# A change to a kernel

A Trainium2 kernel in Tile for eight cores. Each change is traced through the code before it is run; then its result is given, and at the end why.

## The kernel

This version passes the check below. Lines that stand in the diff are not repeated here, as marked.

~~~python
# ... lines 1 to 3 stand in the diff
F32 = mybir.dt.float32
BF = mybir.dt.bfloat16
FP16 = mybir.dt.float16
AF = mybir.ActivationFunctionType
OP = mybir.AluOpType
AX = mybir.AxisListType
EPS = 1e-5
E = 8
def input_shard_spec():
    ax = ("core_a", "core_b", "hbm")
    return {"L0_attn_x": (ax, None, None), "L0_c": (ax, None)}
def _tables():
    t = np.arange(256)
    f = np.arange(128)
    ang = 2 * np.pi * np.outer(t, f) / 256.0
    cf = np.zeros((256, 256), np.float64)
    cf[:, :128] = np.cos(ang)
    cf[:, 128:] = -np.sin(ang)
    cf[:, 128] = np.cos(np.pi * t)
    cf = cf.reshape(128, 512)
    ga, gb, gs = np.cos(ang).T.copy(), np.cos(ang).T.copy(), np.sin(ang).T.copy()
    ga[0] = 0.5
    gb[0] = 0.5 * np.cos(np.pi * t)
    g = np.concatenate([ga, gs, -gs, gb], axis=1)
    hi = np.arange(128)
# ... lines 29 to 56 stand in the diff
            for j in range(2):
                cc.wait_inc(cc.sems[j], 16, acquire=[every[j][:]])
# ... lines 59 to 71 stand in the diff
    Y.dma_start(out=wmod[:], in_=I["wmod"][:, :])
    wqk = cp.tile([128, 256], BF, name="wqk")
    Y.dma_start(out=wqk[:, 0:128], in_=I["attn_Wq"][:, :])
    Y.dma_start(out=wqk[:, 128:256], in_=I["attn_Wk"][:, :])
    brow = cp.tile([1, 3, 128], BF, name="brow")
    for i, k in enumerate(("attn_bq", "attn_bk")):
        P_.dma_start(out=brow[:, i, :], in_=I[k][None, :])
# ... lines 79 to 84 stand in the diff
    wvo = cp.tile([128, 256], BF, name="wvo")
    Y.dma_start(out=wvo[:, 0:128], in_=I["attn_Wv"][:, :])
    g1r = cp.tile([E, 512], BF, name="g1r")
    Y.dma_start(out=g1r[:], in_=I["ffn_g1"][:, :])
    w2 = cp.tile([128, E, 4, 128], BF, name="w2")
# ... lines 90 to 96 stand in the diff
    brr = cp.tile([1, E], BF, name="brr")
    rows2 = cp.tile([E, 3, 128], BF, name="rows2")
    def ldw(h, which):
        es = slice(4 * h, 4 * h + 4)
        if which == 2:
            Y.dma_start(out=w2[:, es, :, :], in_=I["ffn_W2"][es].rearrange("e (p c) d -> p e c d", c=4))
        else:
            Y.dma_start(out=w1[:, es, :], in_=I["ffn_W1"][es].rearrange("e d f -> d e f"))
# ... lines 105 to 111 stand in the diff
    Y.dma_start(out=wr[:], in_=I["ffn_Wr"][:, :])
    Y.dma_start(out=brr[:], in_=I["ffn_br"][None, :])
    ldw(1, 2)
    Y.dma_start(out=brow[:, 2, :], in_=I["attn_bo"][None, :])
    ldw(1, 1)
    for i, k in enumerate(("ffn_b2", "ffn_g2", "ffn_be2")):
        Y.dma_start(out=rows2[:, i, :], in_=I[k][:, :])
    ones = cp.tile([128, 128], BF, name="ones")
    V.memset(ones[:], 1.0)
    epst = cp.tile([128, 1], F32, name="epst")
    V.memset(epst[:], EPS)
    e0 = cp.tile([1, 128], BF, name="e0")
    V.memset(e0[:], 0.0)
# ... lines 125 to 130 stand in the diff
        t = rp.tile([128, 16], F32, name="lnv")
        tv = t[:, 0:var.free_size()]
        S.activation(tv, var, AF.Ln, bias=epst[:])
# ... lines 134 to 140 stand in the diff
            mm_(t[:], ones[:], ones[:], start=True, stop=True)
    with tc.psum_pool(name="psA", bufs=1) as pa:
        warm(30, pa, "w")
        xn = wp.tile([128, 2, 128], FP16, name="xn")
        st = wp.tile([128, 2, 6], F32, name="st")
        mv = wp.tile([128, 2, 2], F32, name="mv")
        rs = wp.tile([128, 2], F32, name="rs")
        for j in range(2):
            V.bn_stats(st[:, j, :], x[:, j, :])
        for j in range(2):
            V.bn_aggr(mv[:, j, :], st[:, j, :])
        rstd(rs[:], mv[:, :, 1])
        ex = wp.tile([128, 1], F32, name="ex")
        S.activation(ex[:], ccol[:], AF.Exp, scale=-1.0)
        for j in range(2):
            V.tensor_scalar(xn[:, j, :], x[:, j, :], mv[:, j, 0:1], rs[:, j:j + 1], OP.subtract, OP.mult)
        V.tensor_scalar_add(ex[:], ex[:], 1.0)
        V.reciprocal(ex[:], ex[:])
        sil = wp.tile([128, 1], BF, name="sil")
        V.tensor_mul(sil[:], ex[:], ccol[:])
        ph = pa.tile([128, 256], F32, name="ph")
        for j in range(2):
            mm_(ph[:], xn[:, j, :], cft[:, j, :], start=j == 0, stop=j == 1)
        pm = pa.tile([128, 6], F32, name="pm")
        for i, s in enumerate((1, 0, 3, 4, 2, 5)):
# ... lines 166 to 181 stand in the diff
        S.copy(ks[:], pq[:, :, 128:256])
        P = wp.tile([128, 4, 128], BF, name="P")
        for a in range(2):
            V.tensor_tensor(P[:, 2 * a:2 * a + 2, :], pq[:, a, None, 0:128].broadcast_to([128, 2, 128]), ks[:], OP.mult)
# ... lines 186 to 226 stand in the diff
    cb1 = wp.tile([128, 1], F32, name="cb1")
    P_.tensor_scalar(cb1[:], cb, 1.0, None, OP.add)
    wb = wp.tile([128, 1], F32, name="wb")
    P_.tensor_tensor(wb[:], sb, cb1[:], OP.subtract)
    P_.tensor_scalar(wb[:], wb[:], 1.0 / 128, None, OP.mult)
    gr, gp, gn = mcol[:, 4:6], wp.tile([128, 2], F32, name="gp"), wp.tile([128, 2], F32, name="gn")
    ge = wp.tile([128, 2], F32, name="ge")
    P_.tensor_scalar(gp[:], gr, 0.25, None, OP.max)
    P_.tensor_scalar(gn[:], gr, -0.25, None, OP.min)
    P_.tensor_scalar(ge[:], gr, 0.0, None, OP.is_ge)
# ... lines 237 to 250 stand in the diff
    for j in range(2):
        mm_(p8[:], xn[:, j, :], rep[j], start=j == 0, stop=j == 1)
    h8 = wp.tile([128, 128], BF, name="h8")
    S.activation(h8[:], p8[:], AF.Identity, scale=ca1[:], bias=sa)
    pt = pB.tile([128, 2, 4, E], F32, name="pt", tag="pt")
    for i, t in enumerate((g1r, be1r)):
        for c in range(4):
            mm_(pt[:, i, c, :], t[:, c:512:4], eyeb[0:E, 0:E], start=True, stop=True)
    pgb = pB.tile([128, 2, 128], F32, name="pgb", tag="pgb")
    pv = pB.tile([128, 128], F32, name="pv", tag="pv")
    bT = wp.tile([128, 2, 4, E], F32, name="bT")
    S.copy(bT[:, 0], pt[:, 0])
    mm_(pv[:], wvo[:, 0:128], h8[:], start=True, stop=True)
    for i in range(2):
        mm_(pgb[:, i, :], ones[:], dgg[:, i, :], start=True, stop=True)
    gab = wp.tile([128, 2, 128], F32, name="gab")
# ... lines 267 to 274 stand in the diff
    bog = wp.tile([1, 128], BF, name="bog")
    g2r = wp.tile([E, 2, 128], BF, name="g2r")
    wrx = cp.tile([128, E], F32, name="wrx")
    wrc = cp.tile([128, E], F32, name="wrc")
    wrf = cp.tile([128, E], F32, name="wrf")
    brf = cp.tile([1, E], F32, name="brf")
    brB = cp.tile([128, E], F32, name="brB")
    Cm = cp.tile([128, 128], F32, name="Cm")
    sbB = cp.tile([128, 128], F32, name="sbB")
    crow = wp.tile([E, 128], BF, name="crow")
    ssum = wp.tile([128, 1], F32, name="ssum")
    scr = wp.tile([128, 256], FP16, name="scr")
    rsum = wp.tile([128, 1], F32, name="rsum")
# ... lines 288 to 359 stand in the diff
        xT = pd.tile([128, 2, 128], F32, name="xT", tag="A", bufs=2)
        for j in range(2):
            mm_(x1T[:, j, :], x[:, j, :], eyeb[:], start=j == 0, stop=False, skip_group_check=True)
            mm_(x1T[:, j, :], bog[:], ones[0:1, :], start=False, stop=False, skip_group_check=True)
        for j in range(2):
            mm_(xT[:, j, :], ones[0:1, :], ones[0:1, :], start=j == 0, stop=False, skip_group_check=True)
        for j in range(2):
            mm_(px[:, j, :], ws[:, j:256:2], M[:], start=False, stop=False, skip_group_check=True)
        for j in range(2):
            mm_(x1T[:, j, :], M[:], ws[:, j:256:2], start=False, stop=j == 1, skip_group_check=True)
        warm(24, pd, "A", 2)
        st2 = wp.tile([128, 2, 6], F32, name="st2")
        mv2 = wp.tile([128, 2, 2], F32, name="mv2")
        rs2 = wp.tile([128, 2], F32, name="rs2")
        xh = wp.tile([128, 2, 128], FP16, name="xh")
        for j in range(2):
            V.bn_stats(st2[:, j, :], px[:, j, :])
        for j in range(2):
            V.bn_aggr(mv2[:, j, :], st2[:, j, :])
        x1f = wp.tile([128, 2, 128], F32, name="x1f")
        S.copy(x1f[:], x1T[:])
        rstd(rs2[:], mv2[:, :, 1])
        h2T = wp.tile([128, 2, 128], BF, name="h2T")
        for j in range(2):
            V.tensor_scalar(xh[:, j, :], px[:, j, :], mv2[:, j, 0:1], rs2[:, j:j + 1], OP.subtract, OP.mult)
            mm_(xT[:, j, :], xh[:, j, :], eyeh, start=False, stop=j == 1, skip_group_check=True)
        S.copy(h2T[:, 0, :], xT[:, 0, :])
        V.tensor_copy(h2T[:, 1, :], xT[:, 1, :])
# ... lines 388 to 394 stand in the diff
        lgt = wp.tile([128, 2, 2], F32, name="lgt")
        gt = wp.tile([128, 2, 2], F32, name="gt")
        gm = wp.tile([128, 2, E], BF, name="gm")
        gm1 = wp.tile([128, 2, E], F32, name="gm1")
        gm2 = wp.tile([128, 2, E], F32, name="gm2")
        mT = wp.tile([E, 4, 128], BF, name="mT")
        gT = wp.tile([E, 2, 128], BF, name="gT")
        g2s = wp.tile([128, 4, 128], BF, name="g2s")
        box = {}
        def pl_():
            box["pl"] = pl = pd.tile([128, 2, E], F32, name="pl", tag="Z")
            for j in range(2):
                mm_(pl[:, j, :], x1f[:, j, :], wrf[:], start=True, stop=True)
        vq, aq = [], []
        def vtiny(n=1):
            for _ in range(n):
                if vq:
                    vq.pop(0)()
        for j in range(2):
            vq.append(lambda j=j: V.scalar_tensor_tensor(lg[:, j, :], box["pl"][:, j, :], rs2[:, j:j + 1], brB[:], OP.mult, OP.add))
        for j in range(2):
            vq.append(lambda j=j: V.max(top[:, j, :], lg[:, j, :]))
        vq.append(lambda: V.tensor_sub(dl[:], top[:, :, 1], top[:, :, 0]))
# ... lines 418 to 423 stand in the diff
            S.activation(lgt[:, 0, :], l1[:], AF.Copy, scale=-1.0)
        def gates2():
            S.activation(gt[:].rearrange("p k j -> p (k j)"), lgt[:].rearrange("p k j -> p (k j)"), AF.Exp)
        def gates3():
            P_.tensor_tensor(gm1[:], m[:, 0], gt[:, 0, :, None].broadcast_to([128, 2, E]), OP.mult)
            P_.tensor_tensor(gm2[:], m[:, 1], gt[:, 1, :, None].broadcast_to([128, 2, E]), OP.mult)
            P_.tensor_tensor(gm[:], gm1[:], gm2[:], OP.add)
        def masksT():
# ... lines 432 to 438 stand in the diff
            for i in range(4):
                mm_(psel[:, i, :], mT[:, i, :], g2r[:, 0, :], start=True, stop=True)
            S.copy(g2s[:], psel[:])
        def gatesT():
            pgT = pd.tile([E, 2, 128], F32, name="pgT", tag="Z")
            for j in range(2):
                mm_(pgT[:, j, :], gm[:, j, :], eyeb[:], start=True, stop=True)
            S.copy(gT[:], pgT[:])
        def zstart():
# ... lines 448 to 586 stand in the diff
        z = wp.tile([128, 2, 2, 128], BF, name="z")
        sz = wp.tile([128, 2, 2, 6], F32, name="sz")
        mz = wp.tile([128, 2, 2, 2], F32, name="mz")
        lz = wp.tile([128, 2, 2], F32, name="lz")
        rz = wp.tile([128, 2, 2], F32, name="rz")
        w = wp.tile([128, 2, 2, 128], BF, name="wz")
        acc = wp.tile([128, 2, 128], F32, name="acc")
        for j in range(2):
            S.activation(z[:, j], Zv[:, :, j, :], AF.Relu)
        def stats(j):
            for k in range(2):
                V.bn_stats(sz[:, j, k, :], z[:, j, k, :])
            for k in range(2):
                V.bn_aggr(mz[:, j, k, :], sz[:, j, k, :])
        def rzs(j):
            S.activation(lz[:, j], mz[:, j, :, 1], AF.Ln, bias=epst[:])
            for k in range(2):
                S.activation(rz[:, j, k:k + 1], lz[:, j, k:k + 1], AF.Exp, scale=-0.5, bias=lgt[:, k, j:j + 1])
        def ws_(j):
            for k in range(2):
                V.scalar_tensor_tensor(w[:, j, k, :], z[:, j, k, :], mz[:, j, k, 0:1], g2v[:, k, j, :], OP.subtract, OP.mult)
        def fin(j):
            V.scalar_tensor_tensor(acc[:, j, :], w[:, j, 0, :], rz[:, j, 0:1], px[:, j, :], OP.mult, OP.add)
            V.scalar_tensor_tensor(mine[j][:], w[:, j, 1, :], rz[:, j, 1:2], acc[:, j, :], OP.mult, OP.add)
        stats(0)
        rzs(0)
        ws_(0)
        stats(1)
        rzs(1)
        fin(0)
        ws_(1)
        fin(1)
    pg_.__exit__(None, None, None)
~~~

## The check

Each version is built for the chip and then run in the instruction-level simulator with its race detector on. The run must end, and the outputs must be finite and agree with the reference within bounds. A version can fail by a data race, a semaphore race, a deadlock, NaN or inf, wrong values, a read of memory that it has not written, or a refusal by the build. The simulator fills memory that was never written with NaN and refuses most reads of bytes that still belong to an earlier tile. Tile gives a tile its slot at its first write; tiles of one tag take their slots in the order in which the code first writes them, while other ready work may be reordered; a deadlock over slots is found when the kernel is built. The race detector takes semaphore waits and drains, with what follows from them, as order. Queue order serves between TensorE's matmuls and transposes, except in the row-tile case below; on another engine it does not order a compute instruction's write after an earlier compute instruction's read, whatever the distance. It also counts as data races, when nothing orders them, two engines on one PSUM bank and 32-partition quadrant, reads included; two matmuls from different row tiles of one tiling mode into one bank and quadrant; and two Pool instructions in which different Q7 cores both read or both write the same 16 partitions, the cores being counted from each operand's start partition. A wait on an engine's compute instruction covers its earlier compute instructions. Most reads of SBUF or PSUM bytes last written under another tensor's name are refused, padding included.

## Change 1, to the kernel above

~~~diff
--- before.py
+++ after.py
@@ -1,3 +1,4 @@
+import ml_dtypes
 import numpy as np
 import concourse.bass as bass
 from concourse import mybir
@@ -29,28 +30,30 @@
     rep = [(2 * hi[:, None] + j == (hi % 8)[None, :]) for j in range(2)]
     mask = (hi // 8)[:, None] == (hi // 8)[None, :]
     c1 = cf.astype(np.float16)
-    c2 = g.astype(np.float16)
+    c2 = (g / 128).astype(np.float16)
     sel = np.zeros((128, 8, 128))
     for e in range(8):
         sel[e, e, :] = 1.0 / 128
+    bf = ml_dtypes.bfloat16
     c3 = np.concatenate([rep[0], rep[1], mask, np.eye(128)], axis=1).astype(np.float16)
-    return c1, c2, c3, sel[:8].reshape(8, 1024).astype(np.float16)
+    return c1, c2, c3, sel[:8].reshape(8, 1024).astype(bf), np.eye(128).astype(bf)
 def kernel(tc, ins, outs):
     nc = tc.nc
     I = {k.replace("L0_", ""): v for k, v in ins.items()}
     out = outs[0]
-    c1np, c2np, c3np, selnp = _tables()
+    c1np, c2np, c3np, selnp, eyenp = _tables()
     c1d = nc.inline_tensor(c1np, name="tab_dft")
     c2d = nc.inline_tensor(c2np, name="tab_idft")
     c3d = nc.inline_tensor(c3np, name="tab_sel")
     c4d = nc.inline_tensor(selnp, name="tab_row")
+    c5d = nc.inline_tensor(eyenp, name="tab_eye")
     nc.scalar.preload_act_table_set("natural_log_exp_and_others")
     with tc.sbuf_pool(name="const", bufs=1) as cp, tc.sbuf_pool(name="work", bufs=1) as wp, \
             tc.sbuf_pool(name="rot", bufs=3) as rp, tc.sbuf_pool(name="ex", bufs=1) as xp:
         mine = [xp.tile([128, 128], BF, name=f"mine{j}") for j in range(2)]
         every = [xp.tile([128, 8, 128], BF, name=f"every{j}") for j in range(2)]
         with tc.manual_schedule():
-            _body(tc, nc, I, c1d, c2d, c3d, c4d, cp, wp, rp, mine)
+            _body(tc, nc, I, c1d, c2d, c3d, c4d, c5d, cp, wp, rp, mine)
         with tc.collective(replica_groups=[list(range(8))], shared_outs=[every[0][:], every[1][:]], sems=2) as cc:
             for j in range(2):
                 cc.remote_dma_broadcast_einops(every[j][:], mine[j][:], remote_sem=cc.sems[j], repeat="R p f -> S p R f")
@@ -59,13 +62,13 @@
         ov = out[:, :, :].rearrange("r (p j) d -> p r j d", j=2)
         for j in range(2):
             nc.sync.dma_start(out=ov[:, :, j, :], in_=every[j][:])
-def _body(tc, nc, I, c1d, c2d, c3d, c4d, cp, wp, rp, mine):
+def _body(tc, nc, I, c1d, c2d, c3d, c4d, c5d, cp, wp, rp, mine):
     V, S, P_, T, Y = nc.vector, nc.scalar, nc.gpsimd, nc.tensor, nc.sync
     mm_ = T.matmul
     x = cp.tile([128, 2, 128], BF, name="x")
     Y.dma_start(out=x[:], in_=I["attn_x"][0].rearrange("(p j) d -> p j d", p=128))
     ccol = cp.tile([128, 1], BF, name="ccol")
-    P_.dma_start(out=ccol[:], in_=I["c"][0:1, :].rearrange("o k -> k o"))
+    Y.dma_start(out=ccol[:], in_=I["c"][0:1, :].rearrange("o k -> k o"))
     wmod = cp.tile([128, 768], BF, name="wmod")
     cft = cp.tile([128, 2, 256], FP16, name="cft")
     Y.dma_start(out=cft[:], in_=c1d[:, :].rearrange("p (j k) -> p j k", j=2))
@@ -79,6 +82,8 @@
     G = cp.tile([128, 4, 256], FP16, name="G")
     Y.dma_start(out=G[:], in_=c2d[:, :].rearrange("p (i t) -> p i t", i=4))
     c3 = cp.tile([128, 512], FP16, name="c3")
+    eyeb = cp.tile([128, 128], BF, name="eyeb")
+    Y.dma_start(out=eyeb[:], in_=c5d[:, :])
     Y.dma_start(out=c3[:], in_=c3d[:, :])
     rep = [c3[:, 0:128], c3[:, 128:256]]
     mask, eyeh = c3[:, 256:384], c3[:, 384:512]
@@ -90,7 +95,6 @@
     w1 = cp.tile([128, E, 512], BF, name="w1")
     be1r = cp.tile([E, 512], BF, name="be1r")
     b1r = cp.tile([E, 512], BF, name="b1r")
-    selt = cp.tile([E, E, 128], FP16, name="selt")
     selb = cp.tile([E, E, 128], BF, name="selb")
     bvc = cp.tile([128, 1], BF, name="bvc")
     wr = cp.tile([128, E], BF, name="wr")
@@ -105,7 +109,7 @@
     ldw(0, 2)
     Y.dma_start(out=be1r[:], in_=I["ffn_be1"][:, :])
     Y.dma_start(out=b1r[:], in_=I["ffn_b1"][:, :])
-    Y.dma_start(out=selt[:], in_=c4d[:, :].rearrange("e (a b) -> e a b", a=E))
+    Y.dma_start(out=selb[:], in_=c4d[:, :].rearrange("e (a b) -> e a b", a=E))
     Y.dma_start(out=wvo[:, 128:256], in_=I["attn_Wo"][:, :])
     ldw(0, 1)
     Y.dma_start(out=bvc[:], in_=I["attn_bv"][:, None])
@@ -125,6 +129,8 @@
     V.memset(e0[:, 0:1], 256.0)
     osc = cp.tile([128, 128], BF, name="osc")
     V.memset(osc[:], 1.0 / 512)
+    saT = cp.tile([128, 128], BF, name="saT")
+    V.memset(saT[:], 0.0)
     onesf = cp.tile([1, 128], F32, name="onesf")
     V.memset(onesf[:], 1.0)
     def rstd(dst, var, p=-0.5):
@@ -134,7 +140,9 @@
         S.activation(dst, tv, AF.Exp, scale=p)
     pg_ = tc.psum_pool(name="psG", bufs=1)
     pG = pg_.__enter__()
-    px = pG.tile([128, 2, 128], F32, name="px")
+    pxs = pG.tile([128, 512], F32, name="pxs")
+    px = pxs[:, 0:256].rearrange("p (j d) -> p j d", j=2)
+    ps2 = pxs[:, 256:272].rearrange("p (e j) -> p e j", e=E)
     def warm(n, pool, tag, bufs=1):
         t = pool.tile([128, 128], F32, name="warm", tag=tag, bufs=bufs)
         for _ in range(n):
@@ -166,16 +174,15 @@
             mm_(pm[:, i:i + 1], wmod[:, s * 128:(s + 1) * 128], sil[:], start=True, stop=True)
         ca1 = wp.tile([128, 1], F32, name="ca1")
         V.tensor_scalar_add(ca1[:], pm[:, 0:1], 1.0)
-        sa256 = wp.tile([128, 1], F32, name="sa256")
-        V.tensor_scalar(sa256[:], pm[:, 1:2], 256.0, None, OP.mult)
+        V.tensor_scalar(saT[:, 0:1], pm[:, 1:2], 256.0, None, OP.mult)
         hf = wp.tile([128, 256], FP16, name="hf")
-        S.activation(hf[:, 1:256], ph[:, 1:256], AF.Copy, scale=ca1[:])
-        V.tensor_scalar(hf[:, 0:1], ph[:, 0:1], ca1[:], sa256[:], OP.mult, OP.add)
+        S.activation(hf[:], ph[:], AF.Copy, scale=ca1[:])
         mcol = wp.tile([128, 6], F32, name="mcol")
         V.tensor_copy(mcol[:], pm[:])
         sa, sb, cb = mcol[:, 1:2], mcol[:, 2:3], mcol[:, 3:4]
         pq = pa.tile([128, 2, 256], F32, name="pq")
         mm_(pq[:, 0, :], e0[:], brow[:, 0:2, :].rearrange("o a b -> o (a b)"), start=True, stop=False)
+        mm_(pq[:, 0, :], saT[:], wqk[:], start=False, stop=False)
         mm_(pq[:, 0, :], hf[:, 0:128], wqk[:], start=False, stop=True)
         mm_(pq[:, 1, :], hf[:, 128:256], wqk[:], start=True, stop=True)
         ks = wp.tile([128, 2, 128], F32, name="ks")
@@ -186,41 +193,55 @@
         pc = pa.tile([128, 256], F32, name="pc")
         for i in range(4):
             mm_(pc[:], P[:, i, :], G[:, i, :], start=i == 0, stop=i == 3)
-        mx = wp.tile([128, 1], F32, name="mx")
-        V.reduce_max(mx[:], pc[:], axis=AX.X)
         nmx = wp.tile([128, 1], F32, name="nmx")
-        V.tensor_scalar(nmx[:], mx[:], -1.0 / 128, None, OP.mult)
+        V.reduce_max(nmx[:], pc[:], axis=AX.X, negate=True)
         sb_ = [wp.tile([128, 256], FP16, name=f"s{i}") for i in range(3)]
-        S.activation(sb_[0][:], pc[:], AF.Exp, bias=nmx[:], scale=1.0 / 128)
-    cur, nxt = sb_[0], sb_[1]
-    rows, cols = 1, 256
-    first = True
-    def swap():
-        nonlocal cur, nxt, first
-        cur, nxt = nxt, (sb_[2] if first else cur)
-        first = False
-    while cols > 1:
-        half = cols // 2
-        a = cur[:].rearrange("p (r c) -> p r c", c=cols)
-        o = nxt[:].rearrange("p (r c) -> p r c", c=half)
-        Lh = a[:, :, 0:half]
-        Rh = a[:, ::-1, half:cols]
-        V.tensor_tensor(o[:, 0:rows, :], Lh, Rh, OP.max)
-        V.tensor_tensor(o[:, rows:2 * rows, :], Lh, Rh, OP.min)
-        swap()
-        d = rows // 2
-        while d >= 1:
-            w = d * half
-            a = cur[:].rearrange("p (g s w) -> p g s w", s=2, w=w)
-            o = nxt[:].rearrange("p (g s w) -> p g s w", s=2, w=w)
-            V.tensor_tensor(o[:, :, 0, :], a[:, :, 0, :], a[:, :, 1, :], OP.max)
-            V.tensor_tensor(o[:, :, 1, :], a[:, :, 0, :], a[:, :, 1, :], OP.min)
-            swap()
-            d //= 2
-        rows, cols = rows * 2, half
-    ws = cur
+        S.activation(sb_[0][:], pc[:], AF.Exp, bias=nmx[:])
     w1e = cp.tile([128, E, 512], BF, name="w1e")
     w2e = cp.tile([128, E, 4, 129], BF, name="w2e")
+    w2s = cp.tile([128, E, 4, 128], BF, name="w2s")
+    mean = wp.tile([128, E, 128], BF, name="mean")
+    def sort():
+        cur, nxt = sb_[0], sb_[1]
+        rows, cols = 1, 256
+        first = True
+        def swap():
+            nonlocal cur, nxt, first
+            cur, nxt = nxt, (sb_[2] if first else cur)
+            first = False
+        n = 0
+        fill = [(e, c) for e in range(6) for c in range(4)]
+        def gap():
+            nonlocal n
+            n += 1
+            if n >= 11 and fill:
+                e, c = fill.pop(0)
+                V.tensor_tensor(w2e[:, e, c, 0:128], w2s[:, e, c, :], mean[:, e, :], OP.subtract)
+        while cols > 1:
+            half = cols // 2
+            a = cur[:].rearrange("p (r c) -> p r c", c=cols)
+            o = nxt[:].rearrange("p (r c) -> p r c", c=half)
+            Lh = a[:, :, 0:half]
+            Rh = a[:, ::-1, half:cols]
+            V.tensor_tensor(o[:, 0:rows, :], Lh, Rh, OP.max)
+            V.tensor_tensor(o[:, rows:2 * rows, :], Lh, Rh, OP.min)
+            gap()
+            swap()
+            d = rows // 2
+            while d >= 1:
+                w = d * half
+                a = cur[:].rearrange("p (g s w) -> p g s w", s=2, w=w)
+                o = nxt[:].rearrange("p (g s w) -> p g s w", s=2, w=w)
+                V.tensor_tensor(o[:, :, 0, :], a[:, :, 0, :], a[:, :, 1, :], OP.max)
+                V.tensor_tensor(o[:, :, 1, :], a[:, :, 0, :], a[:, :, 1, :], OP.min)
+                gap()
+                swap()
+                d //= 2
+            rows, cols = rows * 2, half
+        while fill:
+            e, c = fill.pop(0)
+            V.tensor_tensor(w2e[:, e, c, 0:128], w2s[:, e, c, :], mean[:, e, :], OP.subtract)
+        return cur
     P_.memset(w2e[:, :, :, 128:129], 1.0 / 512)
     bd = wp.tile([128, E, 4, E], BF, name="bd")
     P_.memset(bd[:], 0.0)
@@ -237,14 +258,11 @@
     P_.tensor_tensor(gp[:], gp[:], gn[:], OP.subtract)
     P_.tensor_tensor(gp[:], gp[:], ge[:], OP.mult)
     P_.tensor_tensor(gp[:], gp[:], gn[:], OP.add)
-    eyeb = cp.tile([128, 128], BF, name="eyeb")
-    P_.tensor_copy(eyeb[:], eyeh)
     dgg = wp.tile([128, 2, 128], BF, name="dgg")
     for i in range(2):
         P_.tensor_scalar(dgg[:, i, :], eyeb[:], gp[:, i:i + 1], None, OP.mult)
     Lm = wp.tile([128, 128], BF, name="Lm")
     P_.tensor_scalar(Lm[:], eyeb[:], cb1[:], wb[:], OP.mult, OP.add)
-    P_.tensor_copy(selb[:], selt[:])
     psB = tc.psum_pool(name="psB", bufs=1)
     pB = psB.__enter__()
     p8 = pB.tile([128, 128], F32, name="p8", tag="pv")
@@ -267,8 +285,6 @@
     S.copy(gab[:], pgb[:])
     S.copy(bT[:, 1], pt[:, 1])
     bvf = wp.tile([128, 1], F32, name="bvf")
-    w2s = cp.tile([128, E, 4, 128], BF, name="w2s")
-    nmean = wp.tile([128, E, 128], BF, name="nmean")
     vf = wp.tile([128, 128], F32, name="vf")
     vb = wp.tile([128, 128], BF, name="vb")
     wog = wp.tile([128, 128], BF, name="wog")
@@ -288,72 +304,92 @@
     lsum = wp.tile([128, 1], F32, name="lsum")
     M = wp.tile([128, 128], BF, name="M")
     pcr = pB.tile([E, 128], F32, name="pcr")
-    def scale_g1(e):
+    def scale_pool(e):
         P_.tensor_tensor(w2s[:, e], w2[:, e], bT[:, 0, :, e, None].broadcast_to([128, 4, 128]), OP.mult)
-    def prep(e):
-        pw = pB.tile([128, 512], F32, name="pw", tag="pw", bufs=2)
+    def scale_act(e):
+        for c in range(4):
+            S.activation(w2s[:, e, c, :], w2[:, e, c, :], AF.Copy, scale=bT[:, 0, c, e:e + 1])
+    pws = {}
+    def pw1(e):
+        pws[e] = pw = pB.tile([128, 512], F32, name="pw", tag="pw", bufs=2)
         mm_(pw[:], Lm[:], w1[:, e, :], start=True, stop=False)
         mm_(pw[:], selb[:, e, :], b1r[:], start=False, stop=True)
-        pmn = pB.tile([128, 128], F32, name="pmn", tag="pmn")
+    def pmean(e):
+        pws[8 + e] = pmn = pB.tile([128, 128], F32, name="pmn", tag="pmn")
         for c in range(4):
             mm_(pmn[:], osc[:], w2s[:, e, c, :], start=c == 0, stop=c == 3)
-        S.copy(w1e[:, e, :], pw[:])
-        S.activation(nmean[:, e, :], pmn[:], AF.Copy, scale=-1.0)
-        pw2 = pB.tile([128, 4, 128], F32, name="pw2", tag="pw", bufs=2)
-        mm_(pw2[:], eyeb[:], w2s[:, e], start=True, stop=False)
-        mm_(pw2[:], eyeb[:], nmean[:, e, None, :].broadcast_to([128, 4, 128]), start=False, stop=True)
-        S.copy(w2e[:, e, :, 0:128], pw2[:])
-    scale_g1(0)
+        S.copy(mean[:, e, :], pmn[:])
+    def ew1(e):
+        S.copy(w1e[:, e, :], pws[e][:])
+    scale_pool(0)
     P_.tensor_copy(bvf[:], bvc[:])
+    pw1(0)
+    scale_act(1)
+    pmean(0)
+    pw1(1)
+    ew1(0)
     S.activation(vf[:], pv[:], AF.Identity, bias=bvf[:])
-    S.activation(scr[:], sb_[0][:], AF.Copy, accum_out=ssum[:])
-    S.activation(lsum[:], ssum[:], AF.Ln)
-    S.activation(rsum[:], lsum[:], AF.Exp, scale=-1.0)
-    prep(0)
-    scale_g1(1)
+    scale_pool(2)
     P_.tensor_tensor(vb[:], vf[:], mask, OP.mult)
     P_.tensor_tensor(wog[:], wvo[:, 128:256], gab[:, 0], OP.mult)
-    for e in range(4):
-        P_.tensor_copy(bd[:, e, :, e], bT[:, 1, :, e])
-    prep(1)
-    scale_g1(2)
-    pM = pB.tile([128, 128], F32, name="pM", tag="pv")
-    mm_(pM[:], vb[:], wog[:], start=True, stop=True)
-    S.activation(M[:], pM[:], AF.Copy, scale=rsum[:])
-    for e in range(4, 8):
-        P_.tensor_copy(bd[:, e, :, e], bT[:, 1, :, e])
-    prep(2)
-    scale_g1(3)
+    scale_pool(4)
     P_.tensor_copy(wrx[:], wr[:])
     P_.tensor_scalar(wrc[:], wr[:], cb1[:], None, OP.mult)
     P_.tensor_scalar(Cm[:], eyeh, -1.0 / 128, None, OP.add)
     P_.tensor_copy(sbB[:], sb.broadcast_to([128, 128]))
     P_.tensor_copy(brf[:], brr[:])
-    prep(3)
-    scale_g1(4)
+    scale_pool(6)
+    for e in range(8):
+        P_.tensor_copy(bd[:, e, :, e], bT[:, 1, :, e])
+    P_.tensor_tensor(bog[:], brow[:, 2, :], gab[0:1, 0], OP.mult)
+    P_.tensor_tensor(g2r[:], rows2[:, 1:3, :], gab[0:E, None, 1].broadcast_to([E, 2, 128]), OP.mult)
+    ew1(1)
+    pmean(1)
+    pw1(2)
+    pmean(2)
+    S.activation(scr[:], sb_[0][:], AF.Copy, accum_out=ssum[:])
+    S.activation(lsum[:], ssum[:], AF.Ln)
+    S.activation(rsum[:], lsum[:], AF.Exp, scale=-1.0)
+    ew1(2)
+    scale_act(3)
+    pw1(3)
+    pM = pB.tile([128, 128], F32, name="pM", tag="pv")
+    mm_(pM[:], vb[:], wog[:], start=True, stop=True)
+    pmean(3)
+    S.activation(M[:], pM[:], AF.Copy, scale=rsum[:])
+    ew1(3)
+    pmean(4)
+    pw1(4)
+    scale_act(5)
     pr = pB.tile([128, 2, E], F32, name="pr", tag="pt")
     mm_(pr[:, 0, :], Cm[:], wrc[:], start=True, stop=True)
     mm_(pr[:, 1, :], sbB[:], wrx[:], start=True, stop=False)
     mm_(pr[:, 1, :], onesf[:], brf[:], start=False, stop=True)
+    ew1(4)
+    pmean(5)
+    pw1(5)
     S.copy(wrf[:], pr[:, 0])
     S.copy(brB[:], pr[:, 1])
-    prep(4)
-    P_.tensor_tensor(bog[:], brow[:, 2, :], gab[0:1, 0], OP.mult)
-    scale_g1(5)
-    prep(5)
-    scale_g1(6)
-    prep(6)
-    scale_g1(7)
-    P_.tensor_tensor(g2r[:], rows2[:, 1:3, :], gab[0:E, None, 1].broadcast_to([E, 2, 128]), OP.mult)
+    ew1(5)
+    pmean(6)
+    pw1(6)
+    scale_act(7)
+    ew1(6)
+    pmean(7)
+    pw1(7)
+    ew1(7)
     for j in range(2):
         mm_(px[:, j, :], eyeb[:], x[:, j, :], start=j == 0, stop=False, skip_group_check=True)
         mm_(px[:, j, :], ones[0:1, :], bog[:], start=False, stop=False, skip_group_check=True)
-    prep(7)
+    for e in (6, 7):
+        P_.tensor_tensor(w2e[:, e, :, 0:128], w2s[:, e], mean[:, e, None, :].broadcast_to([128, 4, 128]), OP.subtract)
     mm_(pcr[:], eyeb[0:E, 0:E], rows2[:, 0, :], start=True, stop=False)
     for e in range(E):
         for c in range(4):
             mm_(pcr[:], bd[:, e, c, :], w2[:, e, c, :], start=False, stop=e == E - 1 and c == 3)
     S.copy(crow[:], pcr[:])
+    warm(40, pB, "pgb")
+    ws = sort()
     psB.__exit__(None, None, None)
     with tc.psum_pool(name="psD", bufs=1) as pd:
         x1T = pd.tile([128, 2, 128], F32, name="x1T", tag="Z")
@@ -388,7 +424,8 @@
         h2 = h2T[:].rearrange("p j t -> p (j t)")
         lg = wp.tile([128, 2, E], F32, name="lg")
         top = wp.tile([128, 2, E], F32, name="top")
-        m = wp.tile([128, 2, 2, E], BF, name="m")
+        m = wp.tile([128, 2, 2, E], F32, name="m")
+        mb = wp.tile([128, 2, 2, E], BF, name="mb")
         dl = wp.tile([128, 2], F32, name="dl")
         el = wp.tile([128, 2], F32, name="el")
         l1 = wp.tile([128, 2], F32, name="l1")
@@ -418,6 +455,7 @@
         vq.append(lambda: V.tensor_tensor(m[:, 0], lg[:], top[:, :, 0:1].broadcast_to([128, 2, E]), OP.is_equal))
         vq.append(lambda: V.tensor_tensor(m[:, 1], lg[:], top[:, :, 1:2].broadcast_to([128, 2, E]), OP.is_ge))
         vq.append(lambda: V.tensor_tensor(m[:, 1], m[:, 1], m[:, 0], OP.subtract))
+        vq.append(lambda: V.tensor_copy(mb[:], m[:]))
         def gates():
             S.activation(el[:], dl[:], AF.Exp)
             S.activation(l1[:], el[:], AF.Ln, bias=1.0)
@@ -432,7 +470,7 @@
             pmT = pd.tile([E, 4, 128], F32, name="pmT", tag="Z")
             for k in range(2):
                 for j in range(2):
-                    mm_(pmT[:, 2 * k + j, :], m[:, k, j, :], eyeb[:], start=True, stop=True)
+                    mm_(pmT[:, 2 * k + j, :], mb[:, k, j, :], eyeb[:], start=True, stop=True)
             S.copy(mT[:], pmT[:])
         def selg2():
             psel = pd.tile([128, 4, 128], F32, name="psel", tag="Z")
@@ -448,139 +486,146 @@
             box["Z"] = Z = pd.tile([128, 4, 128], F32, name="Z", tag="Z")
             for i in range(4):
                 mm_(Z[:, i, :], mT[:, i, :], crow[:], start=i == 0, stop=False, skip_group_check=True)
-        mm = wp.tile([128, E, 2, 2], F32, name="mm")
+        mm = wp.tile([128, E, 2], F32, name="mm")
         As = wp.tile([128, E, 2, 128], BF, name="As")
         m2 = wp.tile([128, E, 2], F32, name="m2")
         v1 = wp.tile([128, E, 2], F32, name="v1")
         r1 = wp.tile([128, E, 2], F32, name="r1")
-        mr = wp.tile([128, E, 2, 2], BF, name="mr")
-        pool_sq = (1, 3, 5)
-        dve_relu = (0, 1, 3, 5, 7)
+        mr = wp.tile([128, E, 2, 2], F32, name="mr")
+        dg = wp.tile([128, E, 2, 2, 128], BF, name="dg")
+        pool_sq = (0, 2, 4)
+        dve_relu = (0, 1, 7)
         R, SQ, AA, P1 = {}, {}, {}, {}
         def mm1(e):
             P1[e] = p1 = pd.tile([128, 4, 256], F32, name="p1", bufs=2)
             for c in range(4):
                 mm_(p1[:, c, :], w1e[:, e, c:512:4], h2, start=True, stop=True)
         def relu(e):
-            R[e] = r = rp.tile([128, 4, 256], BF, name="r")
-            SQ[e] = rp.tile([128, 4, 256], BF, name="sq")
-            S.activation(r[:, 0:2], P1[e][:, 0:2], AF.Relu)
+            R[e] = r = rp.tile([128, 4, 256], BF, name="r", bufs=4)
+            SQ[e] = rp.tile([128, 4, 256], BF, name="sq", bufs=4)
             if e in dve_relu:
+                S.activation(r[:, 0:2], P1[e][:, 0:2], AF.Relu)
                 V.tensor_scalar(r[:, 2:4], P1[e][:, 2:4], 0.0, None, OP.max)
-                vtiny()
+                vtiny(2)
             else:
-                S.activation(r[:, 2:4], P1[e][:, 2:4], AF.Relu)
-            (P_ if e in pool_sq else V).tensor_tensor(SQ[e][:], r[:], r[:], OP.mult)
-            vtiny(2)
+                S.activation(r[:], P1[e][:], AF.Relu)
+            if e in pool_sq:
+                P_.tensor_tensor(SQ[e][:], r[:], r[:], OP.mult)
+            else:
+                for h in range(2):
+                    V.tensor_tensor(SQ[e][:, 2 * h:2 * h + 2], r[:, 2 * h:2 * h + 2], r[:, 2 * h:2 * h + 2], OP.mult)
+                    vtiny(2)
         def mm2(e):
             AA[e] = A = pd.tile([128, 2, 130], F32, name="A", tag="A", bufs=2)
             for j in range(2):
                 for c in range(4):
                     mm_(A[:, j, 0:129], R[e][:, c, j * 128:(j + 1) * 128], w2e[:, e, c, :], start=c == 0, stop=c == 3)
+            S.copy(As[:, e], A[:, :, 0:128])
+            V.tensor_copy(mm[:, e, :], A[:, :, 128])
         def sq(e):
             for j in range(2):
                 for c in range(4):
-                    mm_(AA[e][:, j, 129:130], SQ[e][:, c, j * 128:(j + 1) * 128], osc[:, 0:1], start=c == 0, stop=c == 3)
-            S.copy(As[:, e], AA[e][:, :, 0:128])
-            V.tensor_copy(mm[:, e], AA[e][:, :, 128:130])
+                    mm_(ps2[:, e, j:j + 1], SQ[e][:, c, j * 128:(j + 1) * 128], osc[:, 0:1], start=False, stop=c == 3, skip_group_check=True)
         def var_ops(es):
-            n = es.stop - es.start
-            return [lambda: V.tensor_mul(m2[:, es], mm[:, es, :, 0], mm[:, es, :, 0]),
-                    lambda: V.tensor_sub(v1[:, es], mm[:, es, :, 1], m2[:, es]),
+            return [lambda: V.tensor_mul(m2[:, es], mm[:, es], mm[:, es]),
+                    lambda: V.tensor_sub(v1[:, es], ps2[:, es], m2[:, es]),
                     lambda: V.tensor_scalar(v1[:, es], v1[:, es], 0.0, None, OP.max)]
         def rs_ops(es):
             rstd(r1[:, es].rearrange("p a b -> p (a b)"), v1[:, es].rearrange("p a b -> p (a b)"))
         def dg_ops(es):
-            n = es.stop - es.start
-            dg = rp.tile([128, 4, 2, 2, 128], BF, name="dg", bufs=2)
             ops = []
-            for k in range(2):
-                ops.append(lambda k=k: V.tensor_tensor(mr[:, es, k, :], m[:, k, :, es].rearrange("p j e -> p e j"), r1[:, es], OP.mult))
-            for i in range(n):
-                ops.append(lambda i=i: V.tensor_tensor(
-                    dg[:, i].rearrange("p k j d -> p (k j) d"), eyeb[:, None, :].broadcast_to([128, 4, 128]),
-                    mr[:, es.start + i].rearrange("p k j -> p (k j)")[:, :, None].broadcast_to([128, 4, 128]), OP.mult))
-            return ops, dg
-        def selmm(es, dg, last):
+            for e in range(es.start, es.stop):
+                for j in range(2):
+                    for k in range(2):
+                        ops.append(lambda e=e, k=k, j=j: V.tensor_scalar(
+                            dg[:, e, k, j, :], eyeb[:], m[:, k, j, e:e + 1], r1[:, e, j:j + 1], OP.mult, OP.mult))
+            return ops
+        def selmm(es, last=False):
             Z = box["Z"]
-            n = es.stop - es.start
-            for j in range(2):
-                for k in range(2):
-                    for i in range(n):
-                        mm_(Z[:, 2 * k + j, :], dg[:, i, k, j, :], As[:, es.start + i, j, :], start=False, stop=last and i == n - 1, skip_group_check=True)
-        G1, G2, G3 = slice(0, 4), slice(4, 7), slice(7, 8)
+            for e in range(es.start, es.stop):
+                for j in range(2):
+                    for k in range(2):
+                        mm_(Z[:, 2 * k + j, :], dg[:, e, k, j, :], As[:, e, j, :], start=False, stop=last and e == es.stop - 1, skip_group_check=True)
+        G1, G2, G3, G4 = slice(0, 3), slice(3, 5), slice(5, 7), slice(7, 8)
         mm1(0)
         pl_()
         relu(0)
         mm1(1)
         relu(1)
         mm2(0)
-        sq(0)
         mm1(2)
         relu(2)
+        vtiny(3)
         gates()
+        mm2(1)
+        sq(1)
+        mm1(3)
         vq.append(lambda: V.tensor_add(lgt[:, 1, :], dl[:], lgt[:, 0, :]))
-        mm2(1)
-        masksT()
-        sq(1)
+        relu(3)
         vtiny(8)
         gates2()
-        mm1(3)
-        relu(3)
+        masksT()
         gates3()
         mm2(2)
-        selg2()
-        sq(2)
+        sq(0)
         mm1(4)
         relu(4)
+        selg2()
         mm2(3)
-        gatesT()
         sq(3)
         mm1(5)
+        relu(5)
+        gatesT()
+        mm2(4)
+        sq(2)
+        zstart()
+        for j in range(2):
+            mm_(px[:, j, :], gT[:, j, :], g2r[:, 1, :], start=False, stop=False, skip_group_check=True)
         vq += var_ops(G1)
+        mm1(6)
+        relu(6)
+        vtiny(8)
+        rs_ops(G1)
+        mm2(5)
+        sq(4)
+        sq(5)
+        vq += var_ops(G2)
         vtiny(1)
-        relu(5)
-        vtiny(4)
-        rs_ops(G1)
-        mm2(4)
-        zstart()
-        for j in range(2):
-            mm_(px[:, j, :], gT[:, j, :], g2r[:, 1, :], start=False, stop=j == 1, skip_group_check=True)
-        sq(4)
-        mm1(6)
-        ops, dg1 = dg_ops(G1)
-        vq += ops
-        relu(6)
-        vtiny(4)
-        mm2(5)
+        vq += dg_ops(G1)
+        vtiny(6)
         mm1(7)
-        selmm(G1, dg1, False)
-        vtiny(8)
         relu(7)
-        sq(5)
+        rs_ops(G2)
+        vtiny(20)
+        selmm(G1)
         mm2(6)
         sq(6)
-        vq += var_ops(G2)
-        vtiny(4)
-        rs_ops(G2)
+        vq += var_ops(G3)
+        ops = dg_ops(G2)
+        vtiny(1)
+        for o in ops[0:2]:
+            o()
+        vtiny(1)
+        for o in ops[2:4]:
+            o()
+        vtiny(1)
+        for o in ops[4:8]:
+            o()
+        rs_ops(G3)
         mm2(7)
         sq(7)
-        ops, dg2 = dg_ops(G2)
-        vq += ops
-        vtiny(2)
-        vq2 = var_ops(G3)
-        vq2[0]()
-        vtiny(1)
-        vq2[1]()
-        vtiny(1)
-        vq2[2]()
-        rs_ops(G3)
-        vtiny(9)
-        selmm(G2, dg2, False)
-        ops, dg3 = dg_ops(G3)
-        for o in ops:
+        selmm(G2)
+        vq += var_ops(G4)
+        ops = dg_ops(G3)
+        for n_, o in enumerate(ops):
             o()
-        selmm(G3, dg3, True)
+            if n_ % 2:
+                vtiny(1)
+        rs_ops(G4)
+        selmm(G3)
+        for o in dg_ops(G4):
+            o()
+        selmm(G4, True)
         Z = box["Z"]
         Zv = Z[:].rearrange("p (k j) d -> p k j d", k=2)
         g2v = g2s[:].rearrange("p (k j) d -> p k j d", k=2)
~~~

### Trace

1. The hunks, in order.
   - Tables: `c2` becomes `g / 128`, `sel` becomes bf16, and a new bf16 eye `c5d` is added.
   - Loads: `ccol` moves from Pool to SP. `eyeb` and `selb` come by DMA and `selt` goes.
   - New `saT`. `px` becomes a view of `pxs`, whose columns 256:272 are `ps2`.
   - `hf` becomes one activation, and the shift goes into a matmul with `saT`.
   - The max is negated and the 1/128 scale is dropped.
   - The sort becomes `sort()`, with `w2e` subtractions as filler, and is called later.
   - The weight preparation is split into `scale_pool`, `scale_act`, `pw1`, `pmean`, `ew1`.
   - `m` is F32, with a bf16 copy `mb`.
   - In the expert loop, second moments go to `ps2`, `r`/`sq` get `bufs=4`, `dg` is one tile for all experts, and the groups and the `vtiny` counts change.

2. Scaling. Does 1/128 apply exactly once? `c2 = (g / 128)` scales `pc`. `V.reduce_max(nmx[:], pc[:], ..., negate=True)` gives -max(pc), and the Exp has that bias and no scale. The smallest useful table entry, sin(2π/256)/128 ≈ 1.9e-4, is normal in fp16. The argument is the same as before. The negate operand shows no conflict with its `[128,1]` F32 output.

3. The shift. The old code set hf[:,0] = ph·ca1 + 256·sa. Now `hf` = ph·ca1, and `mm_(pq[:, 0, :], saT[:], wqk[:], start=False, stop=False)` adds saT.T@wqk. Only column 0 of `saT` is non-zero, so only row 0 gains 256·sa·wqk, which is the same sum. The `saT` memset covers all 128 columns, and `V.tensor_scalar(saT[:, 0:1], ...)` follows it in dependency order. The group runs start, middle, stop; `pq[:,1]` starts afterwards in the same bank, when row 0 is complete. The values hold.

4. Loads. `eyeb` is `[128,128]` bf16 from a bf16 table, and `selb` is `[8,8,128]` from `[8,1024]` bf16; 1/128 is exact. Neither casts, so SP may issue them. Does `ccol` on SP cast? The tile is BF, like `x` and `wmod`, which SP also loads without a cast. The printed lines do not give c's dtype separately, but nothing marks it as different.

5. `pxs` is 512 F32, or 2 KiB: one bank. Does `ps2` inherit stale bits or NaN? The only start in that bank is `mm_(px[:, j, :], eyeb[:], ..., start=j == 0`, before any `sq`. By the Trainium skill's PSUM page, it clears the bits of the whole 2 KiB bank, so columns 256:272 are clear. In `sq(1)`, the c=0 matmul with start=False overwrites and c=1..3 add. Each (e, j) column gets four matmuls. No later matmul in that bank has start=True, so neither `px` nor earlier `ps2` columns lose their bits. The later `gT` matmul on `px` adds onto set bits.

6. Can TensorE writing `ps2` for expert 6 meet VectorE reading `ps2[:, 3:5]`, or `px`, in one bank? Both are views of the single tile `pxs`, and Tile serializes two engines on one bank within a tensor, whatever the columns. `manual_schedule` fixes the order; the printed code still contains no hand-made waits, so the dependencies remain Tile's. This closes as an added wait.

7. The sort's buffers. Does it overwrite `sb_[0]` while `scr` reads it? The first swap makes cur=s1, nxt=s2; afterwards s1 and s2 alternate, so s0 is only read. Stages: 8 levels plus 0+1+...+7 = 28 gives 36 gaps. Filling starts at n=11, so 26 gaps serve 24 fills, e=0..5. Pool writes e=6,7 before the call. Columns 0:128 are thus all written, and column 128 by the memset. `w2s` and `mean` for every e are emitted before `sort()`.

8. Weight preparation slots. `pw` has two: pw1(0), pw1(1), ew1(0), ew1(1), pw1(2), ew1(2), pw1(3), ew1(3), pw1(4), ... pw1(2) takes slot 0 after ew1(0); pw1(3) takes slot 1 after ew1(1). Every `pmn` is copied inside `pmean`. `scale_act(3)` precedes pmean(3), as do 5 before 5 and 7 before 7; Pool's 2, 4 and 6 are early. `pM` reuses "pv" after `vf` has read it, and `warm(40, pB, "pgb")` comes after `gab`. No wait points forward in the text, so no cycle appears. The tags of pB still total pv, pt, pgb, pcr, pmn, two pw: seven banks plus `pxs`.

9. Queue `vq`, first part. Nine entries: two lg, two max, dl, three m, one mb. relu(0) pops 2; relu(1) pops 2+2+2, to 8; `vtiny(3)` pops mb. `gates()` then reads a written `dl`. The lgt add goes in and relu(3) pops it, before `gates2()`. `masksT()` reads the written `mb`.

10. Middle and last. var_ops(G1), three entries, enters after sq(1), sq(0), sq(2); relu(6) pops all three before rs_ops(G1). G2's var_ops follow sq(3), sq(4): one pops, then 12 dg entries join, `vtiny(6)` pops two var and four dg, relu(7) pops six, and `vtiny(20)` takes the last two before `selmm(G1)`. G3's three vars pop among the G2 diagonals, before rs_ops(G3). G4's three pop at odd n_ within eight ops, before rs_ops(G4). No diagonal is read unwritten.

11. Slots of `r`/`sq`, four each. relu(4) needs one free slot of each: mm2(0) and sq(0) are earlier. Before relu(5), sq(1) and sq(3) are earlier too, and before relu(6) and relu(7) also sq(2), with mm2(0) to mm2(3): all earlier in the code. A deadlock over these slots does not form. `p1` with two slots: mm1(7) follows relu(5). `A` is copied within mm2.

12. Operands. `V.tensor_scalar(dg..., m[:, k, j, e:e+1], r1[...])` has two F32 pointer scalars; that dtype match is what the F32 `m` gives. `v1 = ps2 - m2` has one PSUM input. `S.activation(r[:], P1[e][:], AF.Relu)` spans two banks, and the skill's advanced-details page allows reading several banks in one instruction. `mr` is allocated but neither written nor read, so it takes no slot. Space: +4 KiB for r/sq, `dg` 8 KiB as before, `selt` -2 KiB; growth is small.

13. Forecast: no fault stands. The riskiest new access is `ps2` sharing the bank with the open `px` group; it closes with the sole `start=j == 0` on `px`, issued before every `sq`, and with Tile's same-bank ordering within `pxs`. What remains is doubt about builder acceptance, so a pass is expected.

Verdict before the run: it passes the check (chance of passing: 77 in 100).

### Result

The version passed the check.

## Why change 1 passed

A near version read memory that it had not written, or went out of bounds:

~~~text
concourse.bass_interp.WorkerFailure: Worker process crashed during simulation: 1 (exit code 1), 2 (exit code 1), 3 (exit code 1), 4 (exit code 1), 5 (exit code 1), 6 (exit code 1), 7 (exit code 1), 8 (exit code 1)
Worker 1 raised RuntimeError: Attempt to read data for sbuf tensor vf_324 (id: 68) accessed memory that's uninitialized
(The other workers' errors are in this exception's `raised`, and on stderr.)
~~~

From that version to this one:

~~~diff
--- before.py
+++ after.py
@@ -324,4 +324,10 @@
     scale_pool(0)
     P_.tensor_copy(bvf[:], bvc[:])
+    pw1(0)
+    scale_act(1)
+    pmean(0)
+    pw1(1)
+    ew1(0)
+    S.activation(vf[:], pv[:], AF.Identity, bias=bvf[:])
     scale_pool(2)
     P_.tensor_tensor(vb[:], vf[:], mask, OP.mult)
@@ -338,10 +344,4 @@
     P_.tensor_tensor(bog[:], brow[:, 2, :], gab[0:1, 0], OP.mult)
     P_.tensor_tensor(g2r[:], rows2[:, 1:3, :], gab[0:E, None, 1].broadcast_to([E, 2, 128]), OP.mult)
-    pw1(0)
-    scale_act(1)
-    pmean(0)
-    pw1(1)
-    ew1(0)
-    S.activation(vf[:], pv[:], AF.Identity, bias=bvf[:])
     ew1(1)
     pmean(1)
~~~

The easiest place to break was the regrouped weight preparation, where Pool and ScalarE work is interleaved by hand. `P_.tensor_tensor(vb[:], vf[:], mask, OP.mult)` reads `vf`, whose only printed writer is `S.activation(vf[:], pv[:], AF.Identity, bias=bvf[:])`. In this version that activation stands before the `vb` multiply, so the read finds a writer in the code and is ordered after it.

The near version placed the same activation, together with `pw1(0)` to `ew1(0)`, after the Pool block that ends in the `g2r` multiply. The `vb` multiply was then traced before `vf` had any writer. Its run stopped with "sbuf tensor vf_324 ... accessed memory that's uninitialized", which names the tensor; the `vb` multiply is the only line of the code that reads it.

The rule is from the language's dependency tracking and the message: order follows the text, and a read traced before its write gets no wait for it.

The other risk, `ps2` in the bank of `px`, holds because `start=j == 0` on `px` is the only start there and precedes every `sq`. The Trainium skill's PSUM page says that such a start clears the written-bits of the whole bank, so each first `sq` matmul overwrites.

On a chip. No chip run of this version is shown, and a pass in the simulator leaves that open.

The trace in hindsight. The forecast was right. Steps 5 and 9 to 11 carried it: the bits of `ps2`, the `vq` order and the slots. The counts of step 7 stand: 8 and 28 make 36 gaps, n from 11 to 36 gives 26 of them, and 24 are used. The trace's gap lies in step 8: it follows `pv` being read by `vf` for the tag reuse but never checks that `vf` is written before the `vb` multiply, the spot where the near version broke. Step 4's dtype of `c` rested on an unprinted fact; the pass settles that, and the builder's acceptance doubted in step 13.

To carry over. When helper calls on several engines are reordered by hand under Tile, check for each intermediate, such as `vf`, that its writer stands in the text before its first reader, whichever engines they run on.
